# WKV mixing, routed experts, block-sparse convolution and a ternary dense layer

A Trainium2 kernel in raw Bass, and a series of changes to it. Each change is traced through the code, then its result is given.

Each engine runs its own instruction stream, and counted semaphores are the only order between streams. The tensor engine first computes 24 projection pieces through five rotating PSUM banks, then runs up to 19 expert tiles (`gate_up`, `turn_h`, `down`) while the scalar and vector engines evacuate them and advance the `wkv` recurrence. In `rest`, tiles that are not used are skipped, and `skip_counts` raises their semaphores to the full counts. As the last tile ends, the eight banks of `eight` are reused: `attend` puts 16 output sums there, `sums_of` adds the expert rows that gpsimd gathered into `yg`, and the result is normalised into `xc`. `whole` and `half_length` then convolve `xc` and `xd`, which is made from it, the vector engine adds the sums to `x1_rows`, and quantised rows go through a last transpose and `dense`.

## The inputs

The reference program's inputs, by name, type and shape:

~~~text
L0_attn_x: float32 [2, 1024, 256]
L0_attn_W_rvk: float32 [768, 256]
L0_attn_W_out: float32 [256, 256]
L0_attn_time_decay: float32 [256]
L0_attn_time_first: float32 [256]
L0_ffn_Wr: float32 [256, 4]
L0_ffn_br: float32 [4]
L0_ffn_Wg: float32 [4, 256, 1024]
L0_ffn_Wu: float32 [4, 256, 1024]
L0_ffn_Wd: float32 [4, 1024, 256]
L1_attn_block_values: float32 [128, 64, 64, 16]
L1_attn_cols: int32 [128]
L1_attn_rows: int32 [128]
L1_ffn_weight: float32 [256, 256]
L1_ffn_rram_variation: float32 [256, 256]
~~~

## The kernel

This version passes the check below. Parts that the changes do not touch are left out, as marked.

~~~python
from contextlib import ExitStack
import numpy as np
import concourse.bass as bass
from concourse import mybir
F32 = mybir.dt.float32
I32 = mybir.dt.int32
F32R = mybir.dt.float32r
ALU = mybir.AluOpType
ACT = mybir.ActivationFunctionType
AX = mybir.AxisListType
ds = bass.ds
P = 128
BATCH, SEQ, C = 2, 1024, 256
NT = BATCH * SEQ // P
KC = C // P
NE, FF = 4, 1024
KF = FF // P
MT = NT + NE - 1
LOADS = MT + 2
QT = 512
ROUNDS = BATCH * SEQ // QT
NBLK, BS, KS = 128, 64, 16
NROW = SEQ // BS
TAPS = KS // 2
XW = C + KS
HW = XW // 2
HC = C // 2
SUPERS = 4
MACROS = 2 * SUPERS
BW = KS * BS // 2
MW = 2 * BW
TRASH = MACROS * TAPS * 2
RING = 4
TH_X, TH_W, SC_W = 0.33, 0.2, 0.6
EPS = 1e-5
UNIT = 12
EXPS = 6
STATE = 5
RP = 6
def col_of(i):
    b, half, m = i // 8, (i % 8) // 4, i % 4
    return (2 * half + b) * QT + m * P
def build(nc, x, w_rvk, w_out, decay, first, w_r, b_r, w_g, w_u, w_d, blocks, cols, rows, w_t, rram, out):
    x_v = x.rearrange("(i p) c -> p i c", p=P)
    out_v = out.rearrange("(i p) c -> p i c", p=P)
    slots_x = nc.dram_tensor("slots_x", (LOADS * P, C), F32).ap()
    slots_y = nc.dram_tensor("slots_y", (MT * P, C), F32).ap()
    with ExitStack() as ctx:
        place = {}
        def sb(name, shape, dt=F32):
            place[name] = -(-nc.sbuf_base // 32) * 32
            return ctx.enter_context(nc.sbuf_tensor(name, shape, dt))
        def over(name, base, first_col, cols_):
            return nc.alloc_sbuf_tensor_at(name, [P, cols_], F32R, offset=place[base] + 4 * first_col)[:, :]
        def bank(name):
            return ctx.enter_context(nc.psum_tensor(name, [P, 512], F32))
        def sem(name):
            return ctx.enter_context(nc.semaphore(name))
# ... lines 59 to 67 left out
        def part(cols_):
            nonlocal at
            at += cols_
            assert at <= NE * per_e
            return big[:, at - cols_:at]
# ... lines 73 to 114 left out
        uv = sb("uv", [P, KC])
        carry = sb("carry", [P, KC, ROUNDS + 2, STATE])
        hs = sb("hs", [P, 2, KC])
        cab = sb("cab", [P, 2, KC])
# ... lines 119 to 128 left out
        starts = sb("starts", [P, NT])
        tiles = sb("tiles", [P, LOADS])
        rows_i = sb("rows_i", [P, NBLK], I32)
        cols_i = sb("cols_i", [P, NBLK], I32)
        rc_i = sb("rc_i", [P, 2], I32)
        slot_i = sb("slot_i", [P, NBLK], I32)
        spill = sb("spill", [P, NBLK])
        lower = sb("lower", [P, 1])
        rp_i = sb("rp_i", [P, 2], I32)
        cp_i = sb("cp_i", [P, NBLK], I32)
        own_half = sb("own_half", [P, NBLK])
        srow_i = sb("srow_i", [P, MACROS], I32)
        scol_i = sb("scol_i", [P, MACROS], I32)
        pairs_i = sb("pairs_i", [P, 1], I32)
        pos_i = sb("pos_i", [P, NT], I32)
        eid_i = sb("eid_i", [P, LOADS], I32)
        used_i = sb("used_i", [P, 1], I32)
        top_w = sb("top_w", [P, NT])
        stats = sb("stats", [P, NT, 6])
        mv = sb("mv", [P, NT, 2])
        ve = sb("ve", [P, NT])
        eps = sb("eps", [P, 1])
        root0 = sb("root0", [P, 1])
        rstd = sb("rstd", [P, NT])
        nmr = sb("nmr", [P, NT])
        xq = yg
        xqt_r = over("xqt_r", "tr", 0, NT * C).rearrange("p (k n) -> p k n", k=KC)
        wt_hi = over("wt_hi", "big", NE * per_e + o1 + 512, KC * C).rearrange("p (k c) -> p k c", k=KC)
        wt_lo = over("wt_lo", "th", 512, KC * C).rearrange("p (k c) -> p k c", k=KC)
        e2 = 2 * per_e
        x_hi = over("x_hi", "tr", 0, NT * P * KC).rearrange("p (k n) -> p k n", k=KC)
        x_lo = over("x_lo", "big", e2, NT * P * KC).rearrange("p (k n) -> p k n", k=KC)
# ... lines 161 to 176 left out
        pos = b2[:, 0:16]
        ecmp = b2[:, 16:16 + 3 * LOADS].rearrange("p (s e) -> p s e", e=3)
        eid = b2[:, 80:80 + LOADS]
        key = b2[:, 128:256]
        odd = key
# ... lines 182 to 197 left out
        ring_banks = [pu[0], pg[1], pu[1], pt[0], pg[0]]
        eight = four + pt + [py, pr]
        fade, gain = pt[1][:, :], pr[:, :]
        s_x = [sem(f"s_x{n}") for n in range(4)]
# ... lines 202 to 207 left out
        s_wt = sem("s_wt")
        s_k = sem("s_k")
        s_p = sem("s_p")
        s_ve = sem("s_ve")
# ... lines 212 to 231 left out
        s_cv = sem("s_cv")
        s_sc = sem("s_sc")
        s_bk = [sem(f"s_bk{n}") for n in range(RING)]
        s_ba = sem("s_ba")
        s_xs = sem("s_xs")
        s_xt = sem("s_xt")
        s_xe = sem("s_xe")
        s_gu = sem("s_gu")
        s_th = sem("s_th")
        s_ha = sem("s_ha")
        s_h = sem("s_h")
        s_tr = sem("s_tr")
        s_ht = sem("s_ht")
        s_y = sem("s_y")
        s_ye = sem("s_ye")
        s_ys = [sem("s_ys0"), sem("s_ys1")]
        s_rv = sem("s_rv")
        s_re = sem("s_re")
        s_wk = sem("s_wk")
        s_ex = sem("s_ex")
        s_cu = sem("s_cu")
        s_hs = sem("s_hs")
        s_cab = sem("s_cab")
        s_l1 = sem("s_l1")
        s_gy = [sem(f"s_gy{n}") for n in range(4)]
        s_zz = sem("s_zz")
        s_at = sem("s_at")
        s_e = sem("s_e")
        s_a1 = sem("s_a1")
        s_v1 = sem("s_v1")
        s_q0 = sem("s_q0")
# ... lines 263 to 270 left out
        s_qe = sem("s_qe")
        s_f = sem("s_f")
        s_fa = sem("s_fa")
        s_z1 = sem("s_z1")
        s_za = sem("s_za")
        s_sd2 = sem("s_sd2")
        s_wsum = sem("s_wsum")
        s_xd = sem("s_xd")
        s_xo2 = sem("s_xo2")
        s_sm = sem("s_sm")
        s_ws = [sem(f"s_ws{n}") for n in range(SUPERS)]
        s_sp = sem("s_sp")
        s_sv = sem("s_sv")
        s_o = sem("s_o")
        block = ctx.enter_context(nc.Block())
        N_CONST = 19
        WARM_UP = 12
        E3_TURN = 22
        MID = 8
        CHUNKS = 12
        X_TURN = 29
        EXPS_AT = 19
        SCALED_AT = EXPS_AT + 3
        SOFTMAX_AT = 6
        N_SMALL = 7
        def stepper(s):
            count = [0]
            def step(eng, ins):
                ins.then_inc(s, 1)
                count[0] += 1
                eng.wait_ge(s, count[0])
            return step
        E3_TILE = 9
        ROUND_TILES = 4
        LOOP = 2
        TAIL = LOOP + ROUND_TILES * (ROUNDS - 1)
        MAYBE = MT - 2
        def rest(eng, tile_, finish):
            used = eng.value_load(used_i[0:1, 0:1], min_val=NT, max_val=MT)
            def from_(s):
                if s == MT:
                    return finish(s - 1)
                with eng.If(used > s):
                    tile_(s)
                    from_(s + 1)
                with eng.If(used < s + 1):
                    finish(s - 1)
            from_(MAYBE)
        def skip_counts(eng, pairs_):
            for s_, now, _ in pairs_:
                eng.wait_ge(s_, now)
            for s_, _, more in pairs_:
                eng.sem_inc(s_, more)
        @block.sync
        def _(sp):
            def load_x(n):
                sp.dma_start(x_in[:, 4 * n:4 * n + 4, :], x_v[:, 4 * n:4 * n + 4, :]).then_inc(s_x[n], 16)
# ... lines 328 to 339 left out
            sp.dma_start(rc_i[:, 1:2], cols.unsqueeze(1)).then_inc(s_c, 16)
            sp.wait_ge(s_k, 1)
            sp.dma_start(slots_x.rearrange("(i p) c -> p i c", p=P),
                         zero.unsqueeze(1).to_broadcast([P, LOADS, C])).then_inc(s_zf, 16)
            sp.dma_start(slots_y[MAYBE * P:MT * P, :].rearrange("(i p) c -> p i c", p=P),
                         zero.unsqueeze(1).to_broadcast([P, MT - MAYBE, C])).then_inc(s_zf, 16)
            def load_part(e, part_):
                w = big[:, e * per_e:(e + 1) * per_e]
                to = (w[:, 0:up_at], w[:, up_at:down_at], w[:, down_at:])[part_]
                from_ = (w_g, w_u, w_d)[part_][e]
                sp.dma_start(to.rearrange("p (k f) -> p k f", k=KF if part_ == 2 else KC),
                             from_.rearrange("(k p) f -> p k f", p=P)).then_inc(s_we[e], 16)
            def load_chunk(e, part_, q):
                w = big[:, e * per_e:(e + 1) * per_e]
                if part_ == 2:
                    to = w[:, down_at + q * 2 * C:down_at + (q + 1) * 2 * C].rearrange("p (k c) -> p k c", k=2)
                    from_ = w_d[e, q * 2 * P:(q + 1) * 2 * P, :].rearrange("(k p) c -> p k c", p=P)
                else:
                    k, at_ = q // 2, q % 2 * (FF // 2)
                    to = w[:, (up_at if part_ else 0) + k * FF + at_:][:, 0:FF // 2]
                    from_ = (w_u if part_ else w_g)[e, k * P:(k + 1) * P, at_:at_ + FF // 2]
                sp.dma_start(to, from_).then_inc(s_we[e], 16)
            def expert_here(e):
                sp.wait_ge(s_we[e], 16 * (CHUNKS if e else 3))
                sp.sem_inc(s_wt, 1)
            for n in range(RING):
# ... lines 366 to 372 left out
            def refill(n, slot):
                sp.wait_ge(s_ba, n - RING + 1)
                one = blocks[n:n + 1] if isinstance(n, int) else blocks[ds(n, 1)]
                sp.dma_start(ring[:, slot, :], one.rearrange("a p w -> p (a w)")).then_inc(s_bk[slot], 16)
            def refills_with(e, first_turn):
                for m in range(CHUNKS):
                    refill(RING * first_turn + m, m % RING)
                    load_chunk(e, m // 4, m % 4)
            def refills(a_, b_):
                with sp.Fori(a_, b_) as i:
                    for n in range(RING):
                        refill(RING * i + n, n)
            expert_here(0)
            refills(1, 2)
            sp.wait_ge(s_rv, RP * ROUNDS)
            refills_with(1, 2)
            refills(5, 6)
# ... lines 390 to 393 left out
            refills(10, E3_TURN)
            sp.wait_ge(s_wk, UNIT * KC * (ROUNDS - 1))
            refills_with(NE - 1, E3_TURN)
            refills(E3_TURN + 3, E3_TURN + 4)
            expert_here(NE - 1)
            refills(E3_TURN + 4, X_TURN)
            sp.wait_ge(s_wk, UNIT * 2 * ROUNDS)
            for q in range(4):
                refill(RING * X_TURN + q, q)
# ... lines 403 to 434 left out
        def _(g):
# ... lines 436 to 452 left out
            step(g, g.iota(starts[:, :], pattern=[[P, NT]], base=0, channel_multiplier=0,
                           allow_small_or_imprecise_dtypes=True))
            step(g, g.iota(tiles[:, :], pattern=[[1, LOADS]], base=0, channel_multiplier=0,
                           allow_small_or_imprecise_dtypes=True))
            step(g, g.memset(not_before, -1.0))
# ... lines 458 to 467 left out
            for c in range(KC):
                whole, hi, lo = (w.rearrange("p k (d c n) -> p k d c n", d=3, c=KC)[:, :, :, c, :]
                                 for w in (wrvk_sb, w_hi, w_lo))
                g.tensor_copy(hi, whole).then_inc(s_wh, 1)
                g.wait_ge(s_wh, 2 + c)
                g.tensor_tensor(lo, whole, hi.bitcast(F32), ALU.subtract).then_inc(s_w2, 1)
            g.memset(acc[:, :], 0.0).then_inc(s_az, 1)
            g.wait_ge(s_pi, 1)
# ... lines 476 to 482 left out
            def add_block(n, place, turn, first_add=False):
                slot = g.value_load(slot_i[0:1, ds(n, 1)], min_val=0, max_val=TRASH)
                g.wait_ge(s_bk[place], 16 * turn)
                if not first_add:
                    g.wait_ge(s_ba, n)
                a = acc_runs[:, ds(slot, TAPS, 2), :]
                g.tensor_tensor(a, a, ring[:, place, :].rearrange("p (j o) -> p j o", j=TAPS), ALU.add)\
                    .then_inc(s_ba, 1)
            for n in range(RING):
                add_block(n, n, 1, first_add=n == 0)
            with g.Fori(1, NBLK // RING) as i:
                for n in range(RING):
                    add_block(RING * i + n, n, i + 1)
            for n in range(NBLK // RING * RING, NBLK):
                add_block(n, n % RING, n // RING + 1)
            g.wait_ge(s_y, MT)
            g.memset(xc[:, :, :, 0:KS - 1], 0.0).then_inc(s_zz, 1)
            for n in range(2):
                g.wait_ge(s_ys[n], 16 * ((MT + 1 - n) // 2 + 1))
            for i in range(NT):
                g.indirect_dma_start(out=yg[:, i, :], out_offset=None, in_=slots_y,
                                     in_offset=bass.IndirectOffsetOnAxis(ap=pos_i[:, i:i + 1], axis=0))\
                    .then_inc(s_gy[i // 4], 16)
        @block.scalar
        def _(a):
            def high(n):
                a.wait_ge(s_tp, n + 1)
                a.activation(x_hi[:, :, col_of(2 * n):col_of(2 * n) + 2 * P].rearrange("p k (t n) -> p k t n", t=2),
                             turned[n % 3][:, :].rearrange("p (t k n) -> p k t n", t=2, k=KC), ACT.Copy)\
                    .then_inc(s_ta, 1)
            def deviation(m):
                a.wait_ge(s_ve, m + 1)
                a.activation(ve[:, 4 * m:4 * m + 4], mv[:, 4 * m:4 * m + 4, 1], ACT.Sqrt, bias=eps[:, 0:1])\
                    .then_inc(s_sd, 1)
            def normal(m):
                a.wait_ge(s_rs, m + 1)
                for i in range(4 * m, 4 * m + 4):
                    a.activation(xn[:, i, :], x_in[:, i, :], ACT.Identity, bias=nmr[:, i:i + 1],
                                 scale=rstd[:, i:i + 1]).then_inc(s_xo, 1)
            a.wait_ge(s_k, 2)
            a.activation(root0[:, :], eps[:, :], ACT.Sqrt).then_inc(s_q2, 1)
            deviation(0)
# ... lines 525 to 543 left out
            def piece(j, p, src):
                c, kind = p // 3, p % 3
                a.wait_ge(s_rv, RP * j + p + 1)
                dst = (kvr_loop[:, j - 1] if j else kvr0[:, 0])[:, c, kind, :]
                if kind == 2:
                    a.activation(dst, src[:, :], ACT.Tanh, scale=0.5).then_inc(s_re, 1)
                else:
                    a.activation(dst, src[:, :], ACT.Copy).then_inc(s_re, 1)
            def exps(n, c):
                a.wait_ge(s_wk, UNIT * n + 3)
                a.activation(b2, b1, ACT.Relu).then_inc(s_ex, 1)
                a.activation(b3, b1, ACT.Relu, scale=-1.0).then_inc(s_ex, 1)
                a.wait_ge(s_ex, EXPS * n + 1)
                a.activation(opq[:, 4, 1:QT + 1], b2, ACT.Exp, scale=-1.0).then_inc(s_ex, 1)
                a.wait_ge(s_ex, EXPS * n + 2)
                a.activation(fade, b3, ACT.Exp, scale=-1.0).then_inc(s_ex, 1)
                a.activation(gain, b2, ACT.Exp, scale=-1.0, bias=hs[:, 1, c:c + 1]).then_inc(s_ex, 1)
            def scaled(n, c):
                a.wait_ge(s_wk, UNIT * n + 6)
                a.activation(fade, opq[:, 3, 1:QT + 1], ACT.Copy, scale=cab[:, 1, c:c + 1]).then_inc(s_ex, 1)
            def load_slot_tile(s):
                a.dma_start(xs[:, :], slots_x[ds(s * P, P), :]).then_inc(s_xs, 16)
            def slot_tile_out(s, par):
                a.wait_ge(s_xt, s + 1)
                a.activation(xs_t[:, par, :, :], py[:, C:C + KC * P].rearrange("p (k n) -> p k n", k=KC), ACT.Copy)\
                    .then_inc(s_xe, 1)
                load_slot_tile(s + 1)
            def half_t(s, f):
                a.wait_ge(s_tr, 2 * s + f + 1)
                a.activation(h_t[:, 4 * f:4 * f + 4, :], pt[0][:, :].rearrange("p (k n) -> p k n", k=4), ACT.Copy)\
                    .then_inc(s_ht, 1)
            def tanh(s, f):
                a.wait_ge(s_gu, 2 * s + f + 1)
                a.activation(th[:, f, :], pg[f][:, :], ACT.Tanh, scale=0.5).then_inc(s_th, 1)
            def y_out(s, par, reuse):
                a.wait_ge(s_y, s + 1)
                a.wait_ge(s_ys[par], reuse + 16)
                a.activation(y_sb[:, par, :], py[:, 0:C], ACT.Copy).then_inc(s_ye, 1)
                a.wait_ge(s_ye, s + 1)
                a.dma_start(slots_y[ds(s * P, P), :], y_sb[:, par, :]).then_inc(s_ys[par], 16)
            def tile(s, par, unit=None, first_tile=False, stored=None, late=None):
                tanh(s, 0)
                if late:
                    scaled(*late)
                if not first_tile:
                    half_t(s - 1, 1)
                slot_tile_out(s + 1, 1 - par)
                tanh(s, 1)
                if unit:
                    exps(*unit)
                if not first_tile:
                    y_out(s - 1, 1 - par, stored)
                half_t(s, 0)
# ... lines 597 to 611 left out
            def all_tiles(unit):
                tile(0, 0, unit((1, 1)), first_tile=True)
                tile(1, 1, late=unit((1, 1)), stored=0)
                with a.Fori(0, ROUNDS - 1) as it:
                    for jj in range(ROUND_TILES):
                        u = (it * 2 + (2 + jj // 2), jj // 2)
                        tile(it * ROUND_TILES + (LOOP + jj), (LOOP + jj) % 2,
                             unit(u) if jj % 2 == 0 else None, late=unit(u) if jj % 2 else None,
                             stored=(it * 2 + (LOOP + jj - 1) // 2) * 16)
                for s in range(TAIL, MAYBE):
# ... lines 622 to 625 left out
            with a.If(e9 > NE - 2):
                exps(1, 1)
                scaled(1, 1)
                with a.Fori(1, ROUNDS) as j:
                    for c in range(KC):
                        exps(j * 2 + c, c)
# ... lines 632 to 635 left out
            def finish(s):
                half_t(s, 1)
                y_out(s, s % 2, s // 2 * 16)
                m = MT - 1 - s
                if m:
                    skip_counts(a, [(s_th, 2 * s + 2, 2 * m), (s_xe, s + 2, m), (s_ht, 2 * s + 2, 2 * m),
                                    (s_ye, s + 1, m)])
                    for q in range(s + 1, MT):
                        a.sem_inc(s_ys[q % 2], 16)
            rest(a, lambda s: tile(s, s % 2, stored=(s - 1) // 2 * 16), finish)
            a.activation(ve[:, 0:1], ve[:, 0:1], ACT.Sqrt).then_inc(s_q0, 1)
            def root(m):
                a.wait_ge(s_v1, m + 1)
                a.activation(ve[:, 4 * m:4 * m + 4], mv[:, 4 * m:4 * m + 4, 1], ACT.Sqrt, bias=eps[:, 0:1])\
                    .then_inc(s_q1, 1)
            for m in range(4):
                root(m)
                a.wait_ge(s_nm, m + 1)
                for i in (4 * m + 2, 4 * m + 3):
                    a.activation(xc[:, i // 8, i % 8, KS - 1:KS - 1 + C], x1[:, i, :], ACT.Identity,
                                 bias=nmr[:, i:i + 1], scale=rstd[:, i:i + 1]).then_inc(s_lo, 1)
            a.wait_ge(s_zz, 1)
            for b in range(BATCH):
                a.wait_ge(s_ln, (b + 1) * NT // 4)
                a.wait_ge(s_lo, (b + 1) * NT // 4)
                a.activation(xd[:, b, :, 2, 0:HW - 1], xc[:, b, :, 1:XW - 1:2], ACT.Copy).then_inc(s_xo2, 1)
            for i in range(NT):
                a.wait_ge(s_qt, i + 1)
                a.activation(xqt_r[:, :, col_of(i):col_of(i) + P],
                             four[i % 2][:, 0:KC * P].rearrange("p (k n) -> p k n", k=KC), ACT.Copy).then_inc(s_qe, 1)
        @block.tensor
        def _(t):
            t.wait_ge(s_k, 7)
            def stay_warm(n):
                for _ in range(n):
                    t.matmul(pr[:, 0:P], ident[:, :], ident[:, :], start=True, stop=True)
            stay_warm(WARM_UP)
            def turn_pair(n):
                t.wait_ge(s_xo, 2 * n + 2)
                if n >= 3:
                    t.wait_ge(s_ta, n - 2)
                    t.wait_ge(s_tv, n - 2)
                for tt in range(2):
                    for k in range(KC):
                        q = (tt * KC + k) * P
                        mm = t.transpose(turned[n % 3][:, q:q + P], xn[:, 2 * n + tt, k * P:(k + 1) * P], ident[:, :])
                mm.then_inc(s_tp, 1)
            def piece(j, p, dst):
                c, kind = p // 3, p % 3
                w0 = (2 - kind) * C + c * P
                parts = [(w, src, k) for k in range(KC) for w, src in ((w_hi, x_hi), (w_lo, x_hi), (w_hi, x_lo))]
                for n, (w, src, k) in enumerate(parts):
                    mm = t.matmul(dst[:, :], w[:, k, w0:w0 + P], src[:, k, j * QT:(j + 1) * QT],
                                  start=(n == 0), stop=(n == len(parts) - 1))
                mm.then_inc(s_rv, 1)
            def logits(m, half):
                t.wait_ge(s_ta, 2 * m + half + 1)
                t.wait_ge(s_tv, 2 * m + half + 1)
                for i in range(4 * m + 2 * half, 4 * m + 2 * half + 2):
                    for q, (src, k) in enumerate((src, k) for src in (x_hi, x_lo) for k in range(KC)):
                        mm = t.matmul(py[:, 2 * NE * i:2 * NE * i + 2 * NE], src[:, k, col_of(i):col_of(i) + P],
                                      wr_2[:, k, :], start=(q == 0), stop=(q == 2 * KC - 1))
                if half:
                    mm.then_inc(s_lg, 1)
            def pieces(q0, q1):
                for q in range(q0, q1):
                    if q >= 5:
                        t.wait_ge(s_re, q - 4)
                    else:
                        t.wait_ge(s_w2, 1 + q // 3)
                        t.wait_ge(s_ta, 7 if q == 4 else 2)
                        t.wait_ge(s_tv, 7 if q == 4 else 2)
                    piece(q // RP, q % RP, ring_banks[q % 5])
            turn_pair(0)
            turn_pair(1)
# ... lines 711 to 732 left out
            pieces(5, 6)
            t.wait_ge(s_k, N_CONST)
            t.wait_ge(s_oh, 1)
            t.matmul(py[:, 128:192], not_before, oh.rearrange("p i e -> p e i"), start=True, stop=True)
# ... lines 737 to 746 left out
            t.matmul(py[:, 416:417], first_b, ones[:, 0:1], start=True, stop=True).then_inc(s_gt, 1)
            pieces(14, RP * ROUNDS)
            def gate_up(s, par, f, e):
                for dst, w_at in ((pg[f], 0), (pu[f], up_at)):
                    for k in range(KC):
                        mm = t.matmul(dst[:, :], xs_t[:, par, k, :],
                                      big[:, ds(e * per_e + (w_at + k * FF + 512 * f), 512)],
                                      start=(k == 0), stop=(k == KC - 1))
                mm.then_inc(s_gu, 1)
            def turn_h(s, f, first_half=False):
                t.wait_ge(s_h, 2 * s + f + 1)
                if not first_half:
                    t.wait_ge(s_ht, 2 * s + f)
                for k in range(4):
                    q = 4 * f + k
                    mm = t.transpose(pt[0][:, k * P:(k + 1) * P], h[:, q * P:(q + 1) * P], ident[:, :])
                mm.then_inc(s_tr, 1)
            def turn_slots(s, py_free=None):
                t.wait_ge(s_xs, 16 * (s + 1))
                if py_free is not None:
                    t.wait_ge(s_ye, py_free)
                for k in range(KC):
                    mm = t.transpose(py[:, C + k * P:C + (k + 1) * P], xs[:, k * P:(k + 1) * P], ident[:, :])
                mm.then_inc(s_xt, 1)
            def down(s, after_turn=0):
                e = t.value_load(eid_i[0:1, ds(s, 1)], min_val=0, max_val=NE - 1)
                t.wait_ge(s_ht, 2 * s + 2)
                t.wait_ge(s_ye, s)
                t.wait_ge(s_xe, s + 2 + after_turn)
                for k in range(KF):
                    mm = t.matmul(py[:, 0:C], h_t[:, k, :], big[:, ds(e * per_e + (down_at + k * C), C)],
                                  start=(k == 0), stop=(k == KF - 1))
                mm.then_inc(s_y, 1)
            def tile(s, par, first_tile=False, py_free=None):
                e = t.value_load(eid_i[0:1, ds(s, 1)], min_val=0, max_val=NE - 1)
                t.wait_ge(s_wt, e + 1)
                t.wait_ge(s_xe, s + 1)
                if not first_tile:
                    t.wait_ge(s_h, 2 * s - 1)
                gate_up(s, par, 0, e)
                if not first_tile:
                    turn_h(s - 1, 1)
                turn_slots(s + 1, py_free)
                if not first_tile:
                    t.wait_ge(s_h, 2 * s)
                gate_up(s, par, 1, e)
                if first_tile:
                    t.wait_ge(s_re, RP * ROUNDS)
                else:
                    down(s - 1, after_turn=1)
                turn_h(s, 0, first_half=first_tile)
            t.wait_ge(s_pos, 1)
            t.wait_ge(s_cv, 1)
            t.wait_ge(s_re, RP * ROUNDS)
            turn_slots(0)
            tile(0, 0, first_tile=True)
            tile(1, 1)
            with t.Fori(0, ROUNDS - 1) as it:
                for jj in range(ROUND_TILES):
                    tile(it * ROUND_TILES + (LOOP + jj), (LOOP + jj) % 2, py_free=it * ROUND_TILES + (LOOP + jj - 1))
            for s in range(TAIL, MAYBE):
                tile(s, s % 2, py_free=s - 1)
            def attend_x(i):
                t.matmul(eight[i // 2][:, C * (i % 2):C * (i % 2) + C], ident[:, :], x1[:, i, :],
                         start=True, stop=False)
            def attend_t(i):
                for k in range(KC):
                    mm = t.matmul(eight[i // 2][:, C * (i % 2):C * (i % 2) + C], tr[:, k, col_of(i):col_of(i) + P], wout_sb[:, k, :],
                                  start=False, stop=(k == KC - 1))
                mm.then_inc(s_at, 1)
            def attend(i):
                attend_x(i)
                attend_t(i)
            def finish(s):
                t.wait_ge(s_l1, 16 * 7)
                t.wait_ge(s_wk, UNIT * 2 * ROUNDS)
                t.wait_ge(s_h, 2 * s + 1)
                attend(0)
                turn_h(s, 1)
                attend_x(1)
                attend_x(2)
                down(s)
                attend_t(1)
                attend_t(2)
                m = MT - 1 - s
                if m:
                    skip_counts(t, [(s_xt, s + 2, m), (s_gu, 2 * s + 2, 2 * m), (s_tr, 2 * s + 2, 2 * m), (s_y, s + 1, m)])
                for i in range(3, MID):
                    attend(i)
            rest(t, lambda s: tile(s, s % 2, py_free=s - 1), finish)
            for i in range(MID, NT):
                if i == 8:
                    t.wait_ge(s_ht, 2 * MT)
                if i == 12:
                    t.wait_ge(s_ye, MT)
                    t.wait_ge(s_xe, MT + 1)
                attend(i)
            def dense(i):
                t.wait_ge(s_qe, i + 1)
                if i >= 2:
                    t.wait_ge(s_fa, i - 1)
                dst = four[2 + i % 2][:, 0:C]
                parts = [(k, w) for k in range(KC) for w in (wt_hi, wt_lo)]
                for n, (k, w) in enumerate(parts):
                    mm = t.matmul(dst, xqt_r[:, k, col_of(i):col_of(i) + P],
                                  w[:, k, :], start=(n == 0), stop=(n == 2 * KC - 1))
                mm.then_inc(s_f, 1)
            t.wait_ge(s_zz, 1)
            t.wait_ge(s_ba, NBLK)
            cols_of = [t.value_load(scol_i[0:1, s:s + 1], min_val=0, max_val=NROW // 2 - 1) for s in range(SUPERS)]
            def whole(b, s=0):
                for tap in range(KS):
                    mm = t.matmul(eight[0 if b == 0 else 7][:, 0:C], w2[s][:, tap % 2, tap // 2, :],
                                  xc[:, b, ds(cols_of[s], 1), tap:tap + C].rearrange("p a u -> p (a u)"),
                                  start=(tap == 0), stop=(tap == KS - 1))
                mm.then_inc(s_z1, 1)
            def half_length(out_, w, s, plane):
                for j in range(TAPS):
                    mm = t.matmul(out_, w[:, j, :],
                                  xd[:, :, ds(cols_of[s], 1), plane, j:j + HC].rearrange("p b a u -> p b (a u)"),
                                  start=(j == 0), stop=(j == TAPS - 1))
                mm.then_inc(s_z1, 1)
            t.wait_ge(s_ws[0], 64)
            for b in range(BATCH):
                t.wait_ge(s_ln, (b + 1) * NT // 4)
                t.wait_ge(s_lo, (b + 1) * NT // 4)
                t.wait_ge(s_a1, (b + 1) * NT // 2)
                whole(b)
            t.wait_ge(s_xo2, BATCH)
            for s in range(1, SUPERS):
                t.wait_ge(s_wsum, s)
                half_length(eight[2 * s][:, 0:C].rearrange("p (b u) -> p b u", b=BATCH), w_sum[:, s - 1], s, 2)
                t.wait_ge(s_xd, 2 * BATCH)
                for q in range(2):
                    half_length(eight[2 * s - 1][:, C * q:C * q + C].rearrange("p (b u) -> p b u", b=BATCH),
                                w2[s][:, q, :, :], s, q)
            many = t.value_load(pairs_i[0:1, 0:1], min_val=0, max_val=NBLK)
            with t.If(many > SUPERS):
                t.wait_ge(s_za, 2 * SUPERS)
                t.sem_inc(s_sp, 1)
                with t.Fori(0, NBLK) as n:
                    c = t.value_load(cp_i[0:1, ds(n, 1)], min_val=0, max_val=NROW // 2 - 1)
                    t.wait_ge(s_sm, n * 2 + 2)
                    t.wait_ge(s_sv, n + 1)
                    for tap in range(KS):
                        mm = t.matmul(pt[0][:, :].rearrange("p (b u) -> p b u", b=BATCH),
                                      halved[:, tap % 2, tap // 2, :, :].rearrange("p q o -> p (q o)"),
                                      xc[:, :, ds(c, 1), tap:tap + C].rearrange("p b a u -> p b (a u)"),
                                      start=(tap == 0), stop=(tap == KS - 1))
                    mm.then_inc(s_sp, 1)
            t.wait_ge(s_w1, 1)
            t.wait_ge(s_za, 2 + 2 * (SUPERS - 2))
            for i in range(NT):
                t.wait_ge(s_xq, i // 8 + 1)
                if i >= 2:
                    t.wait_ge(s_qe, i - 1)
                for k in range(KC):
                    mm = t.transpose(four[i % 2][:, k * P:(k + 1) * P], xq[:, i, k * P:(k + 1) * P], ident[:, :])
                mm.then_inc(s_qt, 1)
                if i:
                    dense(i - 1)
            dense(NT - 1)
        @block.vector
        def _(v):
            step = stepper(s_p)
            def moments(m):
                own = range(4 * m, 4 * m + 4)
                v.wait_ge(s_x[m], 16)
                for i in own:
                    ins = v.bn_stats(stats[:, i, :], x_in[:, i, :])
                step(v, ins)
                for i in own:
                    ins = v.bn_aggr(mv[:, i, :], stats[:, i, :])
                ins.then_inc(s_ve, 1)
            def scales(m):
                own = slice(4 * m, 4 * m + 4)
                v.wait_ge(s_sd, m + 1)
                step(v, v.reciprocal(rstd[:, own], ve[:, own]))
                v.scalar_tensor_tensor(out=nmr[:, own], in0=mv[:, own, 0], scalar=-1.0, in1=rstd[:, own],
                                       op0=ALU.mult, op1=ALU.mult).then_inc(s_rs, 1)
            def low(n):
                v.wait_ge(s_ta, n + 1)
                own = slice(col_of(2 * n), col_of(2 * n) + 2 * P)
                v.tensor_tensor(x_lo[:, :, own].rearrange("p k (t n) -> p k t n", t=2),
                                turned[n % 3][:, :].rearrange("p (t k n) -> p k t n", t=2, k=KC),
                                x_hi[:, :, own].bitcast(F32).rearrange("p k (t n) -> p k t n", t=2),
                                ALU.subtract).then_inc(s_tv, 1)
# ... lines 934 to 945 left out
            for n in range(4, NT // 2):
                low(n)
            v.wait_ge(s_k, N_CONST)
            v.wait_ge(s_c, 16 * N_SMALL)
            v.wait_ge(s_lg, ROUNDS)
            halves = py[:, 0:128].rearrange("p (i h e) -> p h i e", h=2, e=NE)
            flat = "p i e -> p (i e)"
# ... lines 953 to 1031 left out
            def wkv(n, j, c, part_, j_static=False):
# ... lines 1033 to 1060 left out
                assert len(steps) == UNIT
                waits = {1: [(s_re, pieces + 1)],
                         3: [(s_re, pieces + 2), (s_ex, EXPS * n + 3)],
                         4: [(s_ex, EXPS * n + 4)],
# ... lines 1065 to 1073 left out
            def act_half(s, f):
                v.wait_ge(s_th, 2 * s + f + 1)
                v.scalar_tensor_tensor(out=th[:, f, :], in0=th[:, f, :], scalar=1.0, in1=pu[f][:, :],
                                       op0=ALU.add, op1=ALU.mult).then_inc(s_ha, 1)
                v.wait_ge(s_ha, 2 * s + f + 1)
                v.scalar_tensor_tensor(out=h[:, 512 * f:512 * f + 512], in0=pg[f][:, :], scalar=0.5,
                                       in1=th[:, f, :], op0=ALU.mult, op1=ALU.mult).then_inc(s_h, 1)
            def tile(s, unit=None, part_a=None, part_b=None, j_static=False):
                act_half(s, 0)
                if unit:
                    wkv(*unit, part_a, j_static)
                act_half(s, 1)
                if unit:
                    wkv(*unit, part_b, j_static)
            PARTS = [((0, 3), (3, 6)), ((6, 9), (9, UNIT))]
            wkv(0, 0, 0, (0, UNIT), j_static=True)
            def all_tiles(unit):
                for s in range(LOOP):
                    tile(s, unit((1, 0, 1)), *PARTS[s], j_static=True)
                with v.Fori(0, ROUNDS - 1) as it:
                    for jj in range(ROUND_TILES):
                        tile(it * ROUND_TILES + (LOOP + jj), unit((it * 2 + (2 + jj // 2), it + 1, jj // 2)), *PARTS[jj % 2])
                for s in range(TAIL, MAYBE):
                    tile(s)
# ... lines 1098 to 1106 left out
            def finish(s):
                m = MT - 1 - s
                if m:
                    skip_counts(v, [(s_ha, 2 * s + 2, 2 * m), (s_h, 2 * s + 2, 2 * m)])
# ... lines 1111 to 1122 left out
            def weight_sum(s):
                v.wait_ge(s_ws[s], 64)
                v.tensor_tensor(w_sum[:, s - 1], w2[s][:, 0, :, :], w2[s][:, 1, :, :], ALU.add).then_inc(s_wsum, 1)
            v.wait_ge(s_y, MT)
            weight_sum(1)
            def sums_of(m):
# ... lines 1129 to 1131 left out
                for i in own:
                    v.scalar_tensor_tensor(out=x1[:, i, :], in0=yg[:, i, :], scalar=top_w[:, i:i + 1],
                                           in1=eight[i // 2][:, C * (i % 2):C * (i % 2) + C],
                                           op0=ALU.mult, op1=ALU.add).then_inc(s_a1, 1)
                v.wait_ge(s_a1, 4 * m + 4)
# ... lines 1137 to 1143 left out
            def normalise(m):
                v.wait_ge(s_q1, m + 1)
                own = slice(4 * m, 4 * m + 4)
                step(v, v.reciprocal(rstd[:, own], ve[:, own]))
                v.scalar_tensor_tensor(out=nmr[:, own], in0=mv[:, own, 0], scalar=-1.0, in1=rstd[:, own],
                                       op0=ALU.mult, op1=ALU.mult).then_inc(s_nm, 1)
                for i in (4 * m, 4 * m + 1):
                    v.tensor_scalar(xc[:, i // 8, i % 8, KS - 1:KS - 1 + C], x1[:, i, :], mv[:, i, 0:1],
                                    rstd[:, i:i + 1], ALU.subtract, ALU.mult).then_inc(s_ln, 1)
            for m in range(4):
                sums_of(m)
                normalise(m)
            v.wait_ge(s_ln, NT // 2)
            v.wait_ge(s_zz, 1)
            for b in range(BATCH):
                v.wait_ge(s_lo, 4 * b + 4)
                evens, odds, nexts = (xc[:, b, :, n:n + XW - 2:2] for n in range(3))
                for q, own in enumerate((evens, nexts)):
                    v.tensor_tensor(xd[:, b, :, q, 0:HW - 1], own, odds, ALU.subtract).then_inc(s_xd, 1)
            for s in range(2, SUPERS):
                weight_sum(s)
            def quantise(b):
                v.wait_ge(s_lo, 4 * b + 4)
                src = xc[:, b, :, KS - 1:KS - 1 + C]
                dst = xq[:, 8 * b:8 * b + 8, :]
                step(v, v.tensor_scalar(dst, src, TH_X, None, ALU.is_gt))
                v.scalar_tensor_tensor(out=dst, in0=src, scalar=-TH_X, in1=dst, op0=ALU.is_lt,
                                       op1=ALU.subtract).then_inc(s_xq, 1)
            quantise(0)
            conv_at = [v.value_load(srow_i[0:1, s:s + 1], min_val=0, max_val=NROW // 2 - 1) for s in range(SUPERS)]
            def whole_sum(b):
                v.wait_ge(s_z1, b + 1)
                if b:
                    v.wait_ge(s_za, b)
                rows_ = x1_rows[:, b, ds(conv_at[0], 1), :].rearrange("p a c -> p (a c)")
                v.tensor_tensor(rows_, rows_, eight[0 if b == 0 else 7][:, 0:C], ALU.add).then_inc(s_za, 1)
            def half_sums(s):
                rows_ = x1_rows[:, :, ds(conv_at[s], 1), :].rearrange("p b a (m q) -> p q b (a m)", q=2)
                n = 2 + 3 * (s - 1)
                both = eight[2 * s][:, 0:C].rearrange("p (b m) -> p b m", b=BATCH)
                v.wait_ge(s_z1, n + 1)
                v.wait_ge(s_za, 2 * s)
                for q in range(2):
                    ins = v.tensor_tensor(rows_[:, q], rows_[:, q], both, ALU.add)
                ins.then_inc(s_za, 1)
                v.wait_ge(s_z1, n + 3)
                v.wait_ge(s_za, 2 * s + 1)
                for q in range(2):
                    ins = v.tensor_tensor(rows_[:, q], rows_[:, q],
                                          eight[2 * s - 1][:, C * q:C * q + C].rearrange("p (b m) -> p b m", b=BATCH), ALU.add)
                ins.then_inc(s_za, 1)
            whole_sum(0)
            quantise(1)
            whole_sum(1)
            for s in range(1, SUPERS):
                half_sums(s)
            v.wait_ge(s_za, 2 * SUPERS)
            many = v.value_load(pairs_i[0:1, 0:1], min_val=0, max_val=NBLK)
            with v.If(many > SUPERS):
                v.sem_inc(s_sv, 1)
                with v.Fori(0, NBLK) as n:
# ... lines 1205 to 1210 left out
                    v.wait_ge(s_sv, n + 1)
                    rows_ = x1_rows[:, :, ds(r, 1), :].rearrange("p b a c -> p b (a c)")
                    v.scalar_tensor_tensor(out=rows_, in0=pt[0][:, :].rearrange("p (b u) -> p b u", b=BATCH),
                                           scalar=spill[:, ds(n, 1)], in1=rows_, op0=ALU.mult, op1=ALU.add)\
                        .then_inc(s_sv, 1)
                v.wait_ge(s_sv, NBLK + 1)
# ... lines 1217 to 1219 left out
def kernel(**inputs):
# ... lines 1221 to 1223 left out
    def chunks(v):
        return v.reshape(KC, P).T
# ... lines 1226 to 1245 left out
    args = {k: nc.dram_tensor(k, v.shape, mybir.dt.from_np(v.dtype), kind="ExternalInput").ap()
            for k, v in arrays.items()}
    out = nc.dram_tensor("out", (BATCH * SEQ, C), F32, kind="ExternalOutput").ap()
# ... lines 1249 to 1252 left out
~~~

## The check

Each version is built for the chip and then run in the instruction-level simulator with its race detector on. The run must end, and the outputs must be finite and agree with the reference within bounds. A version can fail by a data race (a PSUM bank conflict among them), a semaphore race, a deadlock, NaN or inf, wrong values, a read of memory that it has not written, or a refusal by the build. The simulator fills memory that was never written with NaN and refuses most reads of bytes that still belong to an earlier tile.

## Change 1, to the kernel above

~~~diff
--- before.py
+++ after.py
@@ -854,9 +854,9 @@
             t.wait_ge(s_zz, 1)
             t.wait_ge(s_ba, NBLK)
             cols_of = [t.value_load(scol_i[0:1, s:s + 1], min_val=0, max_val=NROW // 2 - 1) for s in range(SUPERS)]
-            def whole(b, s=0):
+            def whole(b, s):
                 for tap in range(KS):
-                    mm = t.matmul(eight[0 if b == 0 else 7][:, 0:C], w2[s][:, tap % 2, tap // 2, :],
+                    mm = t.matmul(eight[s][:, C * b:C * b + C], w2[s][:, tap % 2, tap // 2, :],
                                   xc[:, b, ds(cols_of[s], 1), tap:tap + C].rearrange("p a u -> p (a u)"),
                                   start=(tap == 0), stop=(tap == KS - 1))
                 mm.then_inc(s_z1, 1)
@@ -871,7 +871,7 @@
                 t.wait_ge(s_ln, (b + 1) * NT // 4)
                 t.wait_ge(s_lo, (b + 1) * NT // 4)
                 t.wait_ge(s_a1, (b + 1) * NT // 2)
-                whole(b)
+                whole(b, 0)
             t.wait_ge(s_xo2, BATCH)
             for s in range(1, SUPERS):
                 t.wait_ge(s_wsum, s)
@@ -1176,7 +1176,7 @@
                 if b:
                     v.wait_ge(s_za, b)
                 rows_ = x1_rows[:, b, ds(conv_at[0], 1), :].rearrange("p a c -> p (a c)")
-                v.tensor_tensor(rows_, rows_, eight[0 if b == 0 else 7][:, 0:C], ALU.add).then_inc(s_za, 1)
+                v.tensor_tensor(rows_, rows_, eight[0][:, C * b:C * b + C], ALU.add).then_inc(s_za, 1)
             def half_sums(s):
                 rows_ = x1_rows[:, :, ds(conv_at[s], 1), :].rearrange("p b a (m q) -> p q b (a m)", q=2)
                 n = 2 + 3 * (s - 1)
~~~

The change gives `whole` an explicit `s` and moves the second batch's sum from `eight[7]` to the upper columns of `eight[0]`, both where `whole` writes it and where `whole_sum` reads it. Two things are to be checked: whether the matmuls of `whole(1, 0)` and the read in `whole_sum(0)` are kept from accessing bank `eight[0]` together, and whether `eight[0][:, C:2 * C]` is free when `whole(1, 0)` starts.

`whole` issues `KS` = 16 matmuls and only the last increments `s_z1`. With `s` = 0, batch 0 fills columns 0 to 255 of `eight[0]` and batch 1 fills columns 256 to 511; 512 fp32 columns are one 2 KiB bank. `whole_sum(0)` waits for `s_z1` >= 1, which `whole(0, 0)` alone meets. In front of `whole(1, 0)` the tensor engine waits for `s_ln` >= 8, `s_lo` >= 8 and `s_a1` >= 16, and the vector engine has already passed all three counts when it reaches `whole_sum(0)`. No `s_za` wait stands between the two `whole` calls. The vector read and the second set of matmuls can therefore meet in one bank on all 128 partitions.

The upper columns last held the sum of `attend(1)`. `sums_of` reads it and raises `s_a1` once per tile, and 16 covers every tile, so those columns are free.

Free columns do not help: the Trainium skill's page on PSUM forbids two engines in one bank and quadrant at once, disjoint columns included. The unordered pair is a data race.

Verdict: it fails with a data race.

Result: the version failed with a data race.

~~~text
PsumBankConflict: PSUM bank conflict (core 0): DVE READ(pg0) and the earlier PE WRITE(pg0) both use PSUM bank 0, partitions 0-31, and nothing orders them: the earlier instruction is PE instruction #817 and engine DVE is only synchronized with PE instructions through #801. Two engines may not access one 2048-byte PSUM bank within the same 32-partition quadrant at the same time, reads included and whether or not their bytes overlap (here partitions 0-127 on PE and 0-127 on DVE): the bank is one single-ported RAM per partition and the hardware does not arbitrate. On trn2 the NEFF runs to completion and NRT reports TRAINIUM_NC_ERROR_TYPE_PSUM_COLLISION (NRT_EXEC_COMPLETED_WITH_ERR, code 1004), a colliding read can return corrupted data and a colliding Activation or DVE write is mostly dropped; measured for every pairing of a PE write, an Activation read or write and a DVE read or write in one block, clean across quadrants and across banks. Order the two with a semaphore wait, or put them on different banks. (neuron-cc's scheduler fences such pairs, in a pass concourse does not run; Tile serializes the accesses to each PSUM bank.)
[cut]
~~~

## Change 2, to the kernel above

~~~diff
--- before.py
+++ after.py
@@ -665,7 +665,7 @@
                              four[i % 2][:, 0:KC * P].rearrange("p (k n) -> p k n", k=KC), ACT.Copy).then_inc(s_qe, 1)
         @block.tensor
         def _(t):
-            t.wait_ge(s_k, 7)
+            t.wait_ge(s_k, 8)
             def stay_warm(n):
                 for _ in range(n):
                     t.matmul(pr[:, 0:P], ident[:, :], ident[:, :], start=True, stop=True)
@@ -787,7 +787,9 @@
                 if not first_tile:
                     turn_h(s - 1, 1)
                 turn_slots(s + 1, py_free)
-                if not first_tile:
+                if first_tile:
+                    t.wait_ge(s_re, RP * ROUNDS - 1)
+                else:
                     t.wait_ge(s_h, 2 * s)
                 gate_up(s, par, 1, e)
                 if first_tile:
@@ -797,8 +799,8 @@
                 turn_h(s, 0, first_half=first_tile)
             t.wait_ge(s_pos, 1)
             t.wait_ge(s_cv, 1)
-            t.wait_ge(s_re, RP * ROUNDS)
             turn_slots(0)
+            t.wait_ge(s_re, RP * ROUNDS - 3)
             tile(0, 0, first_tile=True)
             tile(1, 1)
             with t.Fori(0, ROUNDS - 1) as it:
~~~

The change raises the tensor engine's first `s_k` wait to 8 and replaces the full `s_re` wait before `turn_slots(0)` with lower counts placed before each `gate_up` of the first tile. Two things are to be checked: whether each `s_re` count implies that the `ring_banks` entries `gate_up` overwrites have been evacuated, and whether `turn_slots(0)` needs nothing beyond `s_pos`, `s_cv` and `s_xs`.

`RP * ROUNDS` is 24, and piece `q` uses `ring_banks[q % 5]`: piece 19 is in `pg[0]`, 20 in `pu[0]`, 21 in `pg[1]`, 22 in `pu[1]`, 23 in `pt[0]`. Each evacuation on the scalar engine adds one to `s_re`, and that queue is strict FIFO by the Trainium skill's page on PSUM. The first `gate_up` overwrites `pg[0]` and `pu[0]` behind a count of 21, so pieces 0 to 20 are out. The second overwrites `pg[1]` and `pu[1]` behind 23, so 21 and 22 are out. `turn_h` writes `pt[0]` behind the remaining wait for 24. Every bank is free when it is written.

`turn_slots(0)` reads `xs` behind `s_xs` >= 16 and writes columns 256 to 511 of `py`, which is not in `ring_banks`. `s_pos` and `s_cv` are still awaited first, so the removed wait guarded nothing it touches.

The first `s_k` wait only becomes stricter. Each `step` waits for its own count alone, and the counter goes on to `N_CONST` = 19, so 8 is passed.

Verdict: it passes the check.

Result: the version passed the check.

## Change 3, to the kernel above

~~~diff
--- before.py
+++ after.py
@@ -1176,7 +1176,7 @@
                 if b:
                     v.wait_ge(s_za, b)
                 rows_ = x1_rows[:, b, ds(conv_at[0], 1), :].rearrange("p a c -> p (a c)")
-                v.tensor_tensor(rows_, rows_, eight[0 if b == 0 else 7][:, 0:C], ALU.add).then_inc(s_za, 1)
+                v.tensor_tensor(rows_, rows_, eight[0][:, C * b:C * b + C], ALU.add).then_inc(s_za, 1)
             def half_sums(s):
                 rows_ = x1_rows[:, :, ds(conv_at[s], 1), :].rearrange("p b a (m q) -> p q b (a m)", q=2)
                 n = 2 + 3 * (s - 1)
~~~

The change makes `whole_sum` read the second batch's sum from columns `C` to `2 * C` of `eight[0]` instead of from `eight[7]`, and leaves `whole` untouched. Two things are to be checked: whether `whole(1)` writes the columns that `whole_sum(1)` adds to `x1_rows`, and whether the `s_z1` wait orders that read after the write of those columns.

`whole(1)` writes `eight[0 if b == 0 else 7][:, 0:C]`, which is columns 0 to 255 of `eight[7]`. `whole_sum(1)` now reads columns 256 to 511 of `eight[0]`. `whole(0)` writes only columns 0 to 255 there, and `half_length` writes `eight[1]` to `eight[6]`. The last writer of the columns read is `attend(1)`: `eight[1 // 2]`, from column `C`. The `start=True` of `whole(0)` clears written-bits over the bank and leaves the data, as the Trainium skill's page on PSUM states. The read finds the finite old sum of tile 1.

The wait `s_z1` >= 2 follows the last matmul of `whole(1)`, so both `whole` calls are over. The next write to `eight[0]`, a transpose into `four[0]`, waits for `s_za` >= 6, and `whole_sum(1)` supplies the second count. No race arises, but the wait orders the read after a write to another bank.

The batch 1 rows at `conv_at[0]` in `x1_rows` get tile 1's attention sum added in place of their convolution, so the values are wrong.

Verdict: it gives wrong values.

Result: the version gave wrong values.

~~~text
output 0 (2, 1024, 256): relative error 2.958e-01 (under 2e-2 is asked for); farthest at (1, 226, 220): 0.1633072942495346 for -27.094850540161133
~~~

## Change 4, to the kernel above

~~~diff
--- before.py
+++ after.py
@@ -496,10 +496,11 @@
             for n in range(NBLK // RING * RING, NBLK):
                 add_block(n, n % RING, n // RING + 1)
             g.wait_ge(s_y, MT)
-            g.memset(xc[:, :, :, 0:KS - 1], 0.0).then_inc(s_zz, 1)
             for n in range(2):
                 g.wait_ge(s_ys[n], 16 * ((MT + 1 - n) // 2 + 1))
             for i in range(NT):
+                if i == 4:
+                    g.memset(xc[:, :, :, 0:KS - 1], 0.0).then_inc(s_zz, 1)
                 g.indirect_dma_start(out=yg[:, i, :], out_offset=None, in_=slots_y,
                                      in_offset=bass.IndirectOffsetOnAxis(ap=pos_i[:, i:i + 1], axis=0))\
                     .then_inc(s_gy[i // 4], 16)
~~~

The change moves the memset of the leading columns of `xc`, with its `s_zz` increment, behind the `s_ys` waits and the first four gathers into `yg`. Two things are to be checked: whether every reader of `xc[:, :, :, 0:KS - 1]` is ordered after the memset by `s_zz`, and whether the `s_ys` counts that gpsimd now awaits first are reached without any engine needing `s_zz`.

The memset covers columns 0 to 14 of `xc`. `whole` reads `tap:tap + C` from tap 0, behind `t.wait_ge(s_zz, 1)`. The scalar copy of `1:XW - 1:2` into `xd` stands behind `a.wait_ge(s_zz, 1)`, and the vector differences over `evens`, `odds` and `nexts` behind `v.wait_ge(s_zz, 1)`. `normalise`, the scalar normalisation and `quantise` use columns from `KS - 1` = 15 on, disjoint from the memset. The increment sits on the memset itself, so all three reading engines are ordered after it, and `g.wait_ge(s_y, MT)` still precedes it.

With `MT` = 19 gpsimd awaits 176 on `s_ys[0]` and 160 on `s_ys[1]`. Ten even and nine odd tiles give 160 and 144, by `y_out` or by `a.sem_inc(s_ys[q % 2], 16)`; the initial 16 that the first `y_out` on each demands completes both. The scalar engine issues these in `tile` and `finish`, ahead of its `s_zz` wait. The tensor engine's `s_zz` wait follows `rest`, and the vector engine's follows `normalise`. Past the `s_ys` waits, the gather loop contains no wait, so the memset is reached and no circle forms.

Verdict: it passes the check.

Result: the version passed the check.
